# A change to a kernel

A Trainium2 kernel in raw Bass. Each change is traced through the code before it is run; then its result is given, and at the end why.

## The inputs

From the reference program:

~~~python
kernel_name = 'mk_decoder_postln_d4_seqx_r4_c4b520'
~~~

The reference program's inputs, by name, type and shape:

~~~text
x: float32 [8, 256, 256]
ctx_1024: float32 [8, 77, 256]
L0_attn_qkv_w: float32 [256, 768]
L0_attn_qkv_b: float32 [768]
L0_attn_w1_write: float32 [256, 64]
L0_attn_w2_write: float32 [256, 64]
L0_attn_w1_read: float32 [256, 64]
L0_attn_w2_read: float32 [256, 64]
L0_attn_kv_geo_w: float32 [256, 512]
L0_attn_out_w: float32 [256, 256]
L0_attn_out_b: float32 [256]
L0_attn_kv_gate: float32 []
L0_attn_mem_scale: float32 [16]
L0_attn_decay_logits: float32 [16]
L0_xattn_ln1_w: float32 [256]
L0_xattn_ln1_b: float32 [256]
L0_xattn_ln2_w: float32 [256]
L0_xattn_ln2_b: float32 [256]
L0_xattn_Wq: float32 [256, 1024]
L0_xattn_Wkv: float32 [256, 2048]
L0_xattn_Wo: float32 [1024, 256]
L0_ffn_router_w: float32 [256, 8]
L0_ffn_w1: float32 [8, 256, 256]
L0_ffn_w2: float32 [8, 256, 256]
L0_ffn_shared_gate_up: float32 [256, 512]
L0_ffn_shared_down: float32 [256, 256]
L0_ffn_shared_gate_w: float32 [256, 1]
L1_attn_Wq: float32 [256, 256]
L1_attn_bq: float32 [256]
L1_attn_Wk: float32 [256, 256]
L1_attn_bk: float32 [256]
L1_attn_Wv: float32 [256, 256]
L1_attn_bv: float32 [256]
L1_xattn_ln1_g: float32 [256]
L1_xattn_ln1_b: float32 [256]
L1_xattn_ln2_g: float32 [256]
L1_xattn_ln2_b: float32 [256]
L1_xattn_Wq: float32 [256, 1024]
L1_xattn_Wkv: float32 [256, 2048]
L1_xattn_Wo: float32 [1024, 256]
L1_ffn_expert_sel: float32 [16, 256]
L1_ffn_keys: float32 [16, 256, 64]
L1_ffn_values: float32 [16, 64, 256]
L1_ffn_route_scale: float32 [1]
L2_attn_Wq_w: float32 [256, 256]
L2_attn_Wq_b: float32 [256]
L2_attn_Wk_w: float32 [256, 256]
L2_attn_Wk_b: float32 [256]
L2_attn_Wv_w: float32 [256, 256]
L2_attn_Wv_b: float32 [256]
L2_attn_Wo_w: float32 [256, 256]
L2_attn_Wo_b: float32 [256]
L2_xattn_Wq: float32 [256, 256]
L2_xattn_bq: float32 [256]
L2_xattn_Wk: float32 [256, 256]
L2_xattn_bk: float32 [256]
L2_xattn_Wv: float32 [256, 256]
L2_xattn_bv: float32 [256]
L2_xattn_Wp: float32 [256, 256]
L2_xattn_bp: float32 [256]
L2_ffn_rhs: float32 [256, 256]
L3_attn_W_in: float32 [1024, 256]
L3_attn_b_in: float32 [1024]
L3_attn_W_gate: float32 [512, 256]
L3_attn_b_gate: float32 [512]
L3_attn_W_out: float32 [256, 512]
L3_attn_b_out: float32 [256]
L3_attn_A_log: float32 [512, 16]
L3_attn_B_mat: float32 [512, 16]
L3_attn_C_mat: float32 [512, 16]
L3_attn_D_vec: float32 [512]
L3_xattn_Wq: float32 [256, 256]
L3_xattn_bq: float32 [256]
L3_xattn_Wk: float32 [256, 256]
L3_xattn_bk: float32 [256]
L3_xattn_Wv: float32 [256, 256]
L3_xattn_bv: float32 [256]
L3_xattn_Wo: float32 [256, 256]
L3_xattn_bo: float32 [256]
L3_ffn_gate_w: float32 [256, 8]
L3_ffn_w1: float32 [8, 256, 1024]
L3_ffn_w2: float32 [8, 1024, 256]
~~~

## The kernel

This version passes the check below. Parts that the changes do not touch are left out, as marked.

~~~python
from contextlib import ExitStack
import numpy as np
import concourse.bass as bass
from concourse import mybir
F32 = mybir.dt.float32
BF16 = mybir.dt.bfloat16
I32 = mybir.dt.int32
U32 = mybir.dt.uint32
ALU = mybir.AluOpType
ACT = mybir.ActivationFunctionType
AX = mybir.AxisListType
P = 128
B = 8
T = 256
D = 256
C = D // P
TT = T // P
N = B * T
H = 16
HU = 4
HT = P // 16
LW = P // H
CTX = 77
EPS = 1e-5
MASKED = -1e30
BANK = 512
# ... lines 27 to 31 left out
XK = CTX + T
# ... lines 33 to 49 left out
CONST = columns([("ident", 128), ("causal", 128), ("causal_t", 128), ("block", 128), ("tri", 128), ("ones", 128),
# ... lines 51 to 55 left out
PACK = [
# ... lines 57 to 73 left out
def part(image, table, name, chunks=None):
    at, n = table[name]
    v = image[:, at:at + n]
    return v.rearrange("p (c n) -> p c n", c=chunks) if chunks else v
def tail_dve(nc, S, dve, meanwhile=None):
# ... lines 79 to 82 left out
        last = nc.vector.bn_aggr(S.mv[:, tt, :], S.bst[:, tt, :])
# ... lines 84 to 91 left out
        last = nc.vector.tensor_scalar(S.yn[:, tt, :], S.ysb[:, tt, :], S.mv[:, tt, 0:1], S.rstd[:, tt:tt + 1],
                                       ALU.subtract, ALU.mult)
# ... lines 94 to 115 left out
def tail_act(nc, S, act, slot, b):
# ... lines 117 to 119 left out
    nc.scalar.activation(S.x_t[:, :, bass.ds(b * T, T)],
                         S.O[:, slot, :].rearrange("p (c t) -> p c t", c=C), ACT.Copy).then_inc(S.o_free[slot], 1)
def pool_residual(nc, S, pool, b, bias=None):
# ... lines 123 to 131 left out
def dve_output(nc, S, dve, slot, meanwhile=None):
# ... lines 133 to 140 left out
def sync_x(nc, S, sp, b):
    sp.wait_ge(S.xc_free, 1)
    sp.sem_inc(S.xc_free, -1)
    sp.dma_start(S.xc[:, :, 1:1 + T], S.x_t[:, :, bass.ds(b * T, T)]).then_inc(S.xc_ready, 16)
def prefetch(nc, S, sp, k):
    if k < len(PACK):
        n = sum(w for _, w in PACK[k].values())
        sp.dma_start(S.arena[k % 2][:, 0:n], S.packs[k]).then_inc(S.weights_ready[k], 16)
def pe_units(nc, S, pe, n_units, scores, transposes, product, o_slot, beside):
    for u in range(n_units + 1):
# ... lines 151 to 165 stand in the diff
    dve.wait_ge(S.s_full, 1)
    dve.sem_inc(S.s_full, -1)
    row_max(u).then_inc(S.max_ready, 1)
def dve_units(nc, S, dve, n_units, row_max, evacuate, normalise, beside):
# ... lines 170 to 173 left out
    for u in range(n_units):
# ... lines 175 to 178 left out
        dve.wait_ge(S.t_full, 1)
        dve.sem_inc(S.t_full, -1)
        evacuate(u).then_inc(S.pt_ready, 1)
        if u in beside:
            beside[u]()
    norm(n_units - 1)
def act_exps(S, act, exps, u):
# ... lines 186 to 191 stand in the diff
    NU = len(units)
    key_tiles = 1 if cross else TT
    kn = CTX if cross else P
    def key_range(qt):
        if cross:
            return [0]
        if mask == "block":
            return [qt]
        return list(range(qt + 1)) if mask == "causal" else list(range(TT))
    def o_slot(u):
        return (1 + u) % 2
    with ExitStack() as ctx:
        def sb(name, shape, dt=F32):
            return ctx.enter_context(nc.sbuf_tensor(f"{name}_{k}", shape, dt))
        q_t = sb("q_t", [P, C, T])
# ... lines 207 to 218 stand in the diff
            line = sb("line", [P, TT, 2, H, 6])
            norm2 = sb("norm2", [P, TT, 2, H])
            line_pad = sb("line_pad", [P, TT, 2, H, LW])
            kv = sb("kv", [P, TT, 2, H, DH16])
# ... lines 223 to 229 left out
        src = cc if cross else S.xc[:, :, 1:1 + T]
        block = ctx.enter_context(nc.Block())
        @block.sync
        def _(sp):
            prefetch(nc, S, sp, k + 1)
            with sp.Fori(0, B) as b:
                sync_x(nc, S, sp, b)
                if cross:
                    sp.dma_start(cc[:], S.ctx_t[:, :, bass.ds(b * CTX, CTX)]).then_inc(S.xc_ready, 16)
            sp.wait_ge(S.xc_free, 1)
        @block.tensor
        def _(pe):
# ... lines 242 to 246 left out
            def transposed(dst, w, x):
                for t in range(C):
                    for c in range(C):
                        last = nc.tensor.matmul(dst[:, t * T:t * T + x.shape[2]], w[:, c, t * P:(t + 1) * P], x[:, c, :],
                                                start=(c == 0), stop=(c == C - 1))
                return last
# ... lines 253 to 256 left out
            def scores(u):
                qt, g = units[u]
                keys = key_range(qt)
# ... lines 260 to 265 left out
                if mask is not None:
                    for at, t, m in heads_of(u):
                        last = nc.tensor.matmul(S.R[:, u % 2, at].rearrange("p (t n) -> p t n", t=m)[:, :, n - P:n], S.ident_b,
# ... lines 269 to 287 stand in the diff
                qt, g = units[u]
                keys = key_range(qt)
                if u == NU - 1:
                    pe.sem_inc(S.t_free[0], 1)
                    pe.sem_inc(S.t_free[1], 1)
# ... lines 293 to 299 stand in the diff
                pe.wait_ge(S.xc_ready, 32 if cross else 16)
                pe.sem_inc(S.xc_ready, -(32 if cross else 16))
# ... lines 302 to 318 stand in the diff
                rd, wr1, wr2 = (part(W, TB, name, C) for name in ("read", "write1", "write2"))
                slot = (1 + tt) % 2
# ... lines 321 to 365 left out
            def gated_keys_transposed():
                pe.wait_ge(S.k_nat_ready, 1)
                pe.sem_inc(S.k_nat_ready, -1)
                for c in range(C):
# ... lines 370 to 374 left out
                    last.then_inc(S.k_full, 1)
# ... lines 376 to 381 left out
            def first_scores():
                pe.wait_ge(S.r_free[0], 1)
# ... lines 384 to 395 stand in the diff
                for qt in range(TT):
                    for c in range(C):
# ... lines 398 to 403 stand in the diff
                    for c in range(C):
                        last = nc.tensor.matmul(S.O[:, 0, qt * D:(qt + 1) * D], attn_t[:, qt, c, :], wo[:, c, :],
                                                start=(c == 0), stop=(c == C - 1))
                last.then_inc(S.y_full, 1)
            if geometry:
                beside = {NU - 2: queries, NU - 1: lambda: coordinates(0), NU: lambda: (coordinates(1), naturals())}
# ... lines 410 to 412 left out
                naturals()
                lines_transposed()
# ... lines 415 to 428 stand in the diff
                    incidences()
                    gated_keys_transposed()
# ... lines 431 to 438 left out
        def _(act):
            act.wait_ge(S.weights_ready[k], 16)
            def exps(u):
                n = len(key_range(units[u][0])) * kn
                for t in range(HU):
# ... lines 444 to 449 stand in the diff
                act.sem_inc(S.setup_dve, -1)
                nc.scalar.activation(log_decay[:], log_decay[:], ACT.Ln)
                act.drain()
                for h in range(H):
                    last = nc.scalar.activation(decay_w[:, h, :], part(S.const, CONST, "steps"), ACT.Exp,
                                                scale=log_decay[:, h:h + 1])
                last.then_inc(S.setup_act, 1)
            def coordinates_naturals():
# ... lines 458 to 465 left out
                for tt in range(TT):
# ... lines 467 to 469 left out
                    nc.scalar.activation(geo[:, tt, :, :, :].rearrange("p a h d -> p (a h d)"),
                                         S.R[:, slot, BANK:2 * BANK], ACT.Copy).then_inc(S.r_free[slot], 1)
            def lines_transposed():
                act.wait_ge(S.lr_full, 1)
                act.sem_inc(S.lr_full, -1)
                nc.scalar.activation(lines_read[:], S.T[:, 1, 0:T], ACT.Copy).then_inc(S.t_free[1], 1)
            def incidences():
                for u, (qt, g) in enumerate(units):
# ... lines 478 to 482 left out
                    nc.scalar.activation(inc2[:, u % 2, 0:HU * n], S.R[:, (1 + u) % 2, 0:HU * n], ACT.Square)\
                        .then_inc(S.r_free[(1 + u) % 2], 1)
                    act.drain().then_inc(S.inc_ready, 1)
# ... lines 486 to 491 stand in the diff
                    act.sem_inc(S.at_full, -1)
                    nc.scalar.activation(attn_t[:].rearrange("p q c t -> p (q c t)"), S.O[:, 1, :], ACT.Copy)\
                        .then_inc(S.o_free[1], 1)
            if geometry:
# ... lines 496 to 505 stand in the diff
                    lines_transposed()
                    tail_act(nc, S, act, 1, b)
                    incidences()
# ... lines 509 to 518 stand in the diff
                act.wait_ge(S.inc_free, 2)
                act.sem_inc(S.inc_free, -2)
        @block.vector
        def _(dve):
# ... lines 523 to 525 left out
            def row_max(u):
                n = len(key_range(units[u][0])) * kn
                return nc.vector.tensor_reduce(neg_max[:, u % 2, :],
                                               S.R[:, u % 2, 0:HU * n].rearrange("p (t n) -> p t n", t=HU),
# ... lines 530 to 536 stand in the diff
                nc.vector.reciprocal(rec[:, u % 2, :], o[:, :, DH16])
                dve.drain()
                nc.vector.tensor_tensor(attn[:, qt, g * HU * DH16:(g + 1) * HU * DH16].rearrange("p (t d) -> p t d", t=HU),
                                        o[:, :, 0:DH16], rec[:, u % 2, :].unsqueeze(2).to_broadcast([P, 4, DH16]), ALU.mult)\
                    .then_inc(S.o_free[o_slot(u)], 1)
            if geometry:
# ... lines 543 to 549 left out
                nc.vector.tensor_scalar(log_decay[:], log_decay[:], 2.0 ** -63, None, ALU.max).then_inc(S.setup_dve, 1)
# ... lines 551 to 555 left out
            def queries():
                dve.wait_ge(S.q_full, 1)
                dve.sem_inc(S.q_full, -1)
                for t in range(C):
                    last = nc.vector.tensor_scalar(q_t[:, t, :], S.R[:, 0, t * T:(t + 1) * T], bq[:, t:t + 1], scale,
                                                   ALU.add, ALU.mult)
                last.then_inc(S.r_free[0], 1)
            own = part(S.const, CONST, "head").unsqueeze(2).to_broadcast([P, HT, key_tiles * kn])
# ... lines 564 to 575 stand in the diff
                    dve.sem_inc(S.k_full, -1)
                    nc.vector.tensor_tensor(k_own[:, c, :, :], S.T[:, c, 0:T].unsqueeze(1).to_broadcast([P, HT, T]), own, ALU.mult)\
                        .then_inc(S.t_free[c], 1)
            def values():
                dve.wait_ge(S.v_full, 1)
                dve.sem_inc(S.v_full, -1)
                dve.sem_inc(S.xc_free, 1)
# ... lines 583 to 591 stand in the diff
                    dve.wait_ge(S.nat_full, 1)
                    dve.sem_inc(S.nat_full, -1)
                    nc.vector.tensor_tensor(kv[:, tt, :, :, :].rearrange("p a h d -> p (a h d)"), S.R[:, slot, 0:BANK],
                                            part(W, TB, "nat_b"), ALU.add).then_inc(S.nat_geo, 1)
                dve.sem_inc(S.xc_free, 1)
# ... lines 597 to 661 left out
            def output(meanwhile=None):
                if out:
                    dve_output(nc, S, dve, 0, meanwhile)
                else:
                    dve.drain()
                    dve.wait_ge(S.xres_ready, 1)
                    dve.sem_inc(S.xres_ready, -1)
                    nc.vector.tensor_tensor(S.ysb[:], attn[:], S.xres[:], ALU.add)
                    dve.drain().then_inc(S.xres_free, 1)
                    tail_dve(nc, S, dve, meanwhile)
            def first_maxima():
                dve_maxima(S, dve, row_max, 0)
            queries()
            if geometry:
                naturals()
                unit_lines()
# ... lines 678 to 683 stand in the diff
            with dve.Fori(0, B - 1):
                dve_units(nc, S, dve, NU, row_max, evacuate, normalise, {NU - 2: queries})
                if geometry:
                    naturals()
                    output(unit_lines)
                    gates()
# ... lines 690 to 697 stand in the diff
        @block.gpsimd
        def _(pool):
            pool.wait_ge(S.weights_ready[k], 16)
            def roots():
                if geometry:
# ... lines 703 to 705 left out
                    nc.gpsimd.tensor_tensor(flat, flat, part(S.const, CONST, "half"), ALU.pow).then_inc(S.norm_root, 1)
            bias = part(W, TB, "bo") if out else None
# ... lines 708 to 716 left out
def perceiver(nc, S, k):
    W, TB = S.arena[k % 2], PACK[k]
    HP = H // 2
    units = [(qt, hp) for qt in range(TT) for hp in range(HP)]
    NU = len(units)
    LATENTS = 4
    KC = [(0, P, CTX), (1, P, CTX + P), (2, CTX, 0)]
# ... lines 724 to 726 left out
    with ExitStack() as ctx:
        def sb(name, shape, dt=F32):
            return ctx.enter_context(nc.sbuf_tensor(f"{name}_{k}", shape, dt))
# ... lines 730 to 739 left out
        prob = sb("prob", [P, 2, 2, XK])
        prob_t = sb("prob_t", [P, 2, 2, 3, P])
# ... lines 742 to 747 left out
        def _(sp):
# ... lines 749 to 751 left out
            with sp.Fori(0, B) as b:
                sp.wait_ge(S.ctx_nt_ready, 1)
                sp.sem_inc(S.ctx_nt_ready, -1)
                sp.dma_start(keys_in[:, :, 0:CTX], ctx_nt[:, :, bass.ds(b * CTX, CTX)]).then_inc(S.xc_ready, 16)
# ... lines 756 to 758 left out
        def _(pe):
# ... lines 760 to 769 left out
            def scores(u):
                qt, hp = units[u]
                for i in range(2):
                    last = nc.tensor.matmul(S.R[:, u % 2, i * BANK:i * BANK + XK],
# ... lines 774 to 790 stand in the diff
                if u == NU - 1:
# ... lines 792 to 798 left out
            def latents():
                pe.wait_ge(S.lat_ready, 1)
                pe.sem_inc(S.lat_ready, -1)
                for tt in range(TT):
                    pe.wait_ge(S.o_free[tt], 1)
                    pe.sem_inc(S.o_free[tt], -1)
                    for c in range(C):
                        last = nc.tensor.transpose(S.O[:, tt, c * P:(c + 1) * P], lat[:, tt, c * P:(c + 1) * P], S.ident)
                    last.then_inc(S.lt_full, 1)
            def queries(j):
                if j == 0:
                    pe.wait_ge(S.lat_t_ready, 1)
                    pe.sem_inc(S.lat_t_ready, -1)
                pe.wait_ge(S.r_free[j], 1)
                pe.sem_inc(S.r_free[j], -1)
                for i in range(4):
                    for c in range(C):
# ... lines 816 to 825 stand in the diff
                        for c in range(C):
# ... lines 827 to 832 stand in the diff
                    for hv in range(2):
                        for c in range(C):
                            last = nc.tensor.matmul(S.R[0:n, kc % 2, hv * BANK:(hv + 1) * BANK], keys_in[:, c, first:first + n],
                                                    wkv[:, c, XI + hv * BANK:XI + (hv + 1) * BANK], start=(c == 0), stop=(c == C - 1))
                    last.then_inc(S.v_full, 1)
            def attention_transposed():
                pe.wait_ge(S.o_free[0], 1)
                pe.sem_inc(S.o_free[0], -1)
                pe.wait_ge(S.o_free[1], 1)
                pe.sem_inc(S.o_free[1], -1)
                for j in range(4):
                    pe.wait_ge(S.t_free[j % 2], 1)
                    pe.sem_inc(S.t_free[j % 2], -1)
                    for c in range(2):
                        for qt in range(TT):
# ... lines 848 to 861 stand in the diff
                                                start=(c == 0), stop=(c == XI // P - 1))
                last.then_inc(S.y_full, 1)
            def first_scores():
# ... lines 865 to 868 left out
                pe.wait_ge(S.k_sb, 1)
# ... lines 870 to 887 stand in the diff
        def _(act):
# ... lines 889 to 896 left out
            def exps(u):
                for i in range(2):
# ... lines 899 to 904 stand in the diff
                    act.sem_inc(S.lt_full, -1)
                    nc.scalar.activation(keys_in[:, :, CTX + tt * P:CTX + (tt + 1) * P],
# ... lines 907 to 920 stand in the diff
                    act.sem_inc(S.at_full, -1)
# ... lines 922 to 940 stand in the diff
        def _(dve):
# ... lines 942 to 957 left out
            for op, name in ((ALU.mult, "ctx_w"), (ALU.add, "ctx_b")):
                dve.drain()
                for t, n in LC:
                    last = nc.vector.tensor_tensor(ctx_n[0:n, t, :], ctx_n[0:n, t, :], part(W, TB, name)[0:n, :], op)
            last.then_inc(S.ctx_norm_ready, 1)
            def row_max(u):
                return nc.vector.tensor_reduce(neg_max[:, u % 2, :],
# ... lines 965 to 972 stand in the diff
                nc.vector.reciprocal(rec[:, u % 2, :], o[:, :, XD])
# ... lines 974 to 986 left out
            def latents(b):
                dve.wait_ge(S.ln_rstd, 1)
                dve.sem_inc(S.ln_rstd, -1)
                for tt in range(TT):
                    last = nc.vector.tensor_scalar(lat[:, tt, :], S.x_nat[:, bass.ds(b * TT + tt, 1), :].rearrange("p a d -> p (a d)"),
                                                   S.mv[:, tt, 0:1], S.rstd[:, tt:tt + 1], ALU.subtract, ALU.mult)
                for op, name in ((ALU.mult, "lat_w"), (ALU.add, "lat_b")):
                    dve.drain()
                    last = nc.vector.tensor_tensor(lat[:], lat[:], part(W, TB, name).unsqueeze(1).to_broadcast([P, TT, D]), op)
                last.then_inc(S.lat_ready, 1)
            def queries(j):
                dve.wait_ge(S.q_full, 1)
                dve.sem_inc(S.q_full, -1)
                nc.vector.tensor_scalar(q_t[:, 4 * j:4 * j + 4, :].rearrange("p i t -> p (i t)"), S.R[:, j, :],
                                        XD ** -0.5, None, ALU.mult).then_inc(S.r_free[j], 1)
            def values():
                for kc, n, first in KC:
                    dve.wait_ge(S.v_full, 1)
                    dve.sem_inc(S.v_full, -1)
                    nc.vector.tensor_copy(v[0:n, kc, :, 0:XD], S.R[0:n, kc % 2, :].rearrange("p (h d) -> p h d", h=H))\
                        .then_inc(S.r_free[kc % 2], 1)
                dve.sem_inc(S.ctx_nt_ready, 1)
            def output(b, meanwhile=None):
                dve.wait_ge(S.y_full, 1)
                dve.sem_inc(S.y_full, -1)
                nc.vector.tensor_tensor(S.ysb[:], S.O[:, 0, :].rearrange("p (t d) -> p t d", t=TT), x_of(b), ALU.add)\
                    .then_inc(S.o_free[0], 1)
                dve.drain()
                tail_dve(nc, S, dve, meanwhile)
# ... lines 1016 to 1019 left out
            values()
            dve_maxima(S, dve, row_max, 0)
            with dve.Fori(0, B - 1) as b:
# ... lines 1023 to 1030 stand in the diff
        def _(pool):
            pool.wait_ge(S.weights_ready[k], 16)
# ... lines 1033 to 1036 left out
            nc.gpsimd.tensor_tensor(crs[:], crs[:], part(S.const, CONST, "neg_half")[:, 0:len(LC)], ALU.pow).then_inc(S.ctx_rstd, 1)
# ... lines 1038 to 1058 left out
def moe_silu(nc, S, k):
    W, TB = S.arena[k % 2], PACK[k]
    E, FC = 8, 2
    with ExitStack() as ctx:
        def sb(name, shape, dt=F32):
            return ctx.enter_context(nc.sbuf_tensor(f"{name}_{k}", shape, dt))
        prob = sb("prob", [P, TT, E])
# ... lines 1066 to 1078 left out
        def _(sp):
# ... lines 1080 to 1082 left out
            sp.wait_ge(S.xc_free, 1)
        @block.tensor
        def _(pe):
# ... lines 1086 to 1102 left out
            with pe.Fori(0, B) as b:
                pe.wait_ge(S.xc_ready, 16)
                pe.sem_inc(S.xc_ready, -16)
# ... lines 1106 to 1138 left out
        def _(act):
            act.wait_ge(S.weights_ready[k], 16)
            with act.Fori(0, B) as b:
# ... lines 1142 to 1148 left out
                for e in range(E + 1):
                    act.wait_ge(S.h_full, 1)
                    act.sem_inc(S.h_full, -1)
                    if e < E:
# ... lines 1153 to 1155 left out
                        nc.scalar.activation(hid[:, e % 2, :], S.R[:, e % 2, 0:FC * T], ACT.Silu).then_inc(S.r_free[e % 2], 1)
                        act.drain().then_inc(S.h_ready, 1)
                    else:
                        nc.scalar.activation(sg[:], S.R[:, e % 2, 0:FC * T], ACT.Silu).then_inc(S.r_free[e % 2], 1)
# ... lines 1160 to 1164 left out
        def _(dve):
            with dve.Fori(0, B) as b:
# ... lines 1167 to 1184 left out
                def add(slot, scale):
# ... lines 1186 to 1213 left out
def moe_relu(nc, S, k):
    W, TB = S.arena[k % 2], PACK[k]
    E, EH, CHOSEN = 16, 64, 4
    HC = E * EH // P
    with ExitStack() as ctx:
        def sb(name, shape, dt=F32):
            return ctx.enter_context(nc.sbuf_tensor(f"{name}_{k}", shape, dt))
        prob = sb("prob", [P, TT, E])
# ... lines 1222 to 1237 left out
        def _(pe):
            keys, values, sel = part(W, TB, "keys", C), part(W, TB, "values", HC), part(W, TB, "sel", C)
# ... lines 1240 to 1338 left out
def int8_product(nc, S, k):
    W, TB = S.arena[k % 2], PACK[k]
    with ExitStack() as ctx:
        def sb(name, shape, dt=F32):
            return ctx.enter_context(nc.sbuf_tensor(f"{name}_{k}", shape, dt))
# ... lines 1344 to 1446 left out
def selective_scan(nc, S, k):
    W, TB = S.arena[k % 2], PACK[k]
# ... lines 1449 to 1452 left out
    with ExitStack() as ctx:
        def sb(name, shape, dt=F32):
            return ctx.enter_context(nc.sbuf_tensor(f"{name}_{k}", shape, dt))
# ... lines 1456 to 1530 left out
        def _(act):
            with act.Fori(0, CT) as ct:
# ... lines 1533 to 1553 left out
                for n in range(NS):
                    act.wait_ge(S.decay_free, 1)
                    act.sem_inc(S.decay_free, -1)
                    nc.scalar.activation(decay[:, n % 2, :].rearrange("p (b t) -> p b t", b=B)[:, :, 1:T],
                                         delta[:].rearrange("p (b t) -> p b t", b=B)[:, :, 1:T], ACT.Exp,
                                         scale=neg_a[:, n:n + 1]).then_inc(S.decay_ready, 1)
# ... lines 1560 to 1618 left out
def moe_capacity(nc, S, k, out):
    W, TB = S.arena[k % 2], PACK[k]
    FC = F3 // P
    ROWS = [(0, P), (1, P), (2, CAP - 2 * P)]
    with ExitStack() as ctx:
        def sb(name, shape, dt=F32):
            return ctx.enter_context(nc.sbuf_tensor(f"{name}_{k}", shape, dt))
# ... lines 1626 to 1628 left out
        prob = sb("prob", [P, TT, E3])
# ... lines 1630 to 1633 left out
        before = sb("before", [P, TT + 1, E3])
# ... lines 1635 to 1799 left out
        def _(dve):
# ... lines 1801 to 1804 left out
            with dve.Fori(0, B) as b:
                dve.wait_ge(S.q_full, 1)
                dve.sem_inc(S.q_full, -1)
                dve.sem_inc(S.xc_free, 1)
# ... lines 1809 to 1921 left out
def decoder(nc, dram, layers=range(12)):
    with ExitStack() as ctx:
        S = Shared()
        def sb(name, shape, dt=F32):
            return ctx.enter_context(nc.sbuf_tensor(name, shape, dt))
        def sem(name):
            return ctx.enter_context(nc.semaphore(name))
        def sems(name, n=2):
            return [sem(f"{name}{i}") for i in range(n)]
        S.s_full = sem("s_full")
# ... lines 1932 to 1941 stand in the diff
        S.y_full = sem("y_full")
        S.at_full = sem("at_full")
        S.yt_full = sem("yt_full")
        S.ln_stat = sem("ln_stat")
        S.ln_rstd = sem("ln_rstd")
        S.yn_ready_pe = sem("yn_ready_pe")
        S.yn_ready_pool = sem("yn_ready_pool")
        S.yn_free = sem("yn_free")
        S.xres_ready = sem("xres_ready")
        S.xres_free = sem("xres_free")
        S.xc_ready = sem("xc_ready")
        S.xc_free = sem("xc_free")
        S.setup_act = sem("setup_act")
        S.setup_dve = sem("setup_dve")
        S.lines_full = sem("lines_full")
        S.nat_full = sem("nat_full")
        S.line_ready = sem("line_ready")
        S.lt_full = sem("lt_full")
        S.inc_full = sem("inc_full")
        S.k_nat_ready = sem("k_nat_ready")
        S.lr_full = sem("lr_full")
        S.lines_sb = sem("lines_sb")
        S.nat_geo = sem("nat_geo")
        S.inc_free = sem("inc_free")
        S.inc_ready = sem("inc_ready")
        S.mem_ready = sem("mem_ready")
        S.gate_exp = sem("gate_exp")
        S.norm_sum = sem("norm_sum")
        S.norm_root = sem("norm_root")
        S.ctx_ready = sem("ctx_ready")
        S.ctx_stat = sem("ctx_stat")
        S.ctx_rstd = sem("ctx_rstd")
        S.ctx_norm_ready = sem("ctx_norm_ready")
        S.ctx_nt_ready = sem("ctx_nt_ready")
        S.lat_ready = sem("lat_ready")
        S.lat_t_ready = sem("lat_t_ready")
        S.k_sb = sem("k_sb")
        S.hid_free = sem("hid_free")
        S.h_ready = sem("h_ready")
        S.sg_ready = sem("sg_ready")
        S.sh_ready = sem("sh_ready")
        S.scan_w = sem("scan_w")
        S.scan_w_pe = sem("scan_w_pe")
        S.scan_w_act = sem("scan_w_act")
        S.scan_w_pool = sem("scan_w_pool")
        S.scan_w_free = sem("scan_w_free")
        S.diag_ready = sem("diag_ready")
        S.state_ready = sem("state_ready")
        S.state_used = sem("state_used")
        S.xp_ready = sem("xp_ready")
        S.decay_ready = sem("decay_ready")
        S.decay_free = sem("decay_free")
        S.zeros_ready = sem("zeros_ready")
        S.slots_clear = sem("slots_clear")
        S.to_ready = sem("to_ready")
        S.to_free = sem("to_free")
        S.scattered = sem("scattered")
        S.dispatched = sem("dispatched")
        S.combined = sem("combined")
        S.gathered = sem("gathered")
        S.ye_free = sem("ye_free")
        S.ye_ready = sem("ye_ready")
        S.out_stored = sem("out_stored")
        S.r_free = sems("r_free")
        S.t_free = sems("t_free")
        S.o_free = sems("o_free")
        S.ew_ready = sems("ew_ready")
        S.ew_free = sems("ew_free")
        S.xe_ready = sems("xe_ready")
        S.xe_free = sems("xe_free")
        S.ye_stored = sems("ye_stored")
        S.weights_ready = sems("weights_ready", len(PACK))
        loaded = ctx.enter_context(nc.semaphore("loaded"))
        set_up = ctx.enter_context(nc.semaphore("set_up"))
        S.x_nat = sb("x_nat", [P, B * TT, D])
        S.x_t = sb("x_t", [P, C, N])
        S.ctx_t = sb("ctx_t", [P, C, B * CTX])
        S.const = sb("const", [P, sum(n for _, n in CONST.values())])
        S.masks = sb("masks", [P, 2, P], BF16)
        ident_b = sb("ident_b", [P, P], BF16)
        S.arena = [sb(f"arena{i}", [P, W_COLS]) for i in range(2)]
        S.xc = sb("xc", [P, C, 1 + T])
        S.xres = sb("xres", [P, TT, D])
        S.ysb = sb("ysb", [P, TT, D])
        S.yn = sb("yn", [P, TT, D])
        S.bst = sb("bst", [P, TT, 6])
        S.mv = sb("mv", [P, TT, 2])
        S.rstd = sb("rstd", [P, TT])
        S.ident = part(S.const, CONST, "ident")
        S.ident_b = ident_b[:]
        S.R = ctx.enter_context(nc.psum_tensor("R", [P, 2, 2 * BANK], F32))
        S.T = ctx.enter_context(nc.psum_tensor("T", [P, 2, BANK], F32))
        S.O = ctx.enter_context(nc.psum_tensor("O", [P, 2, BANK], F32))
        S.packs = [dram[f"pack{i}"] for i in range(len(PACK))]
        S.ctx_dram, S.scan_dram, S.w1_dram, S.w2_dram = dram["ctx"], dram["scan"], dram["w1"], dram["w2"]
        S.xe_dram = nc.dram_tensor("slots_in", (E3 * CAP + N, D), F32, kind="Internal").ap()
        S.ye_dram = nc.dram_tensor("slots_out", (E3 * CAP + 1, D), F32, kind="Internal").ap()
        with nc.Block() as block:
            @block.sync
            def _(sp):
                sp.dma_start(S.const[:], dram["const"]).then_inc(loaded, 16)
# ... lines 2043 to 2049 left out
                sp.sem_inc(S.xc_free, 1)
# ... lines 2051 to 2083 left out
def pack_inputs(i):
# ... lines 2085 to 2095 left out
    def mha(wq, bq, wk, bk, wv, bv, wo=None, bo=None):
# ... lines 2097 to 2141 left out
    const = cat(np.eye(P), np.where(j <= p, 0, MASKED), np.where(p <= j, 0, MASKED), np.where(p // 64 == j // 64, 0, MASKED),
# ... lines 2143 to 2160 left out
~~~

## The check

Each version is built for the chip and then run in the instruction-level simulator with its race detector on. The run must end, and the outputs must be finite and agree with the reference within bounds. A version can fail by a data race, a semaphore race, a deadlock, NaN or inf, wrong values, a read of memory that it has not written, or a refusal by the build. The simulator fills memory that was never written with NaN and refuses most reads of bytes that still belong to an earlier tile.

## Change 1, to the kernel above

~~~diff
--- before.py
+++ after.py
@@ -151,15 +151,16 @@
         if 1 <= u < n_units - 1:
             scores(u + 1).then_inc(S.s_full, 1)
         if u >= 1:
-            pe.wait_ge(S.pt_ready, 1)
-            pe.sem_inc(S.pt_ready, -1)
+            pe.wait_ge(S.pt_ready, 2)
+            pe.sem_inc(S.pt_ready, -2)
             pe.wait_ge(S.o_free[o_slot(u - 1)], 1)
             pe.sem_inc(S.o_free[o_slot(u - 1)], -1)
             product(u - 1).then_inc(S.o_full, 1)
         if u < n_units:
             pe.wait_ge(S.p_ready, 1)
             pe.sem_inc(S.p_ready, -1)
-            transposes(u).then_inc(S.t_full, 1)
+            transposes(u, 0).then_inc(S.t_full, 1)
+            transposes(u, 1).then_inc(S.t_full_act, 1)
         if u in beside:
             beside[u]()
 def dve_maxima(S, dve, row_max, u):
@@ -186,6 +187,15 @@
     act.wait_ge(S.max_ready, 1)
     act.sem_inc(S.max_ready, -1)
     exps(u).then_inc(S.p_ready, 1)
+def act_units(nc, S, act, n_units, exps, evacuate, beside):
+    for u in range(n_units):
+        if u >= 1:
+            act_exps(S, act, exps, u)
+        act.wait_ge(S.t_full_act, 1)
+        act.sem_inc(S.t_full_act, -1)
+        evacuate(u).then_inc(S.pt_ready, 1)
+        if u in beside:
+            beside[u]()
 def attention16(nc, S, k, scale, mask=None, cross=False, out=True, geometry=False):
     W, TB = S.arena[k % 2], PACK[k]
     units = [(qt, g) for qt in range(TT) for g in range(H // HU)]
@@ -207,12 +217,13 @@
         k_own = sb("k_own", [P, C, HT, key_tiles * kn])
         v = sb("v", [P, key_tiles, H, VA16])
         prob = sb("prob", [P, 2, HU * T])
-        prob_t = sb("prob_t", [P, 2, TT, HU, P])
+        prob_t = sb("prob_t", [P, 2, 2, TT, HU // 2, P])
         neg_max = sb("neg_max", [P, 2, 4])
         rec = sb("rec", [P, 2, 4])
         attn = sb("attn", [P, TT, D])
         attn_t = sb("attn_t", [P, TT, C, P])
         cc = sb("cc", [P, C, CTX]) if cross else None
+        bk_own = None if geometry else sb("bk_own", [P, HT])
         if geometry:
             lines = sb("lines", [P, TT, 2, 2, 192])
             prods = sb("prods", [P, TT, 2, 2, 96])
@@ -269,19 +280,19 @@
                                                 (causal if mask == "causal" else blocked).unsqueeze(1).to_broadcast([P, m, P]),
                                                 start=False, stop=True, skip_group_check=True)
                 return last
-            def transposes(u):
+            def transposes(u, half):
                 qt, g = units[u]
-                if u == 0:
+                if u == 0 and half == 0:
                     pe.wait_ge(S.t_free[0], 1)
                     pe.sem_inc(S.t_free[0], -1)
                     pe.wait_ge(S.t_free[1], 1)
                     pe.sem_inc(S.t_free[1], -1)
-                if u >= NU - 2:
+                if u >= NU - 2 and half == 0:
                     pe.sem_inc(S.r_free[u % 2], 1)
                 n = len(key_range(qt)) * kn
                 for i in range(len(key_range(qt))):
-                    for t in range(HU):
-                        last = nc.tensor.transpose(S.T[0:kn, i, t * P:(t + 1) * P],
+                    for t in range(2 * half, 2 * half + 2):
+                        last = nc.tensor.transpose(S.T[0:kn, half, (2 * i + t % 2) * P:(2 * i + t % 2 + 1) * P],
                                                    prob[:, u % 2, t * n + i * kn:t * n + (i + 1) * kn], S.ident)
                 return last
             def product(u):
@@ -293,7 +304,7 @@
                 for t in range(4):
                     for i, key in enumerate(keys):
                         last = nc.tensor.matmul(S.O[:, o_slot(u), t * VA16:(t + 1) * VA16],
-                                                prob_t[0:kn, u % 2, i, t, :], v[0:kn, key, g * HU + t, :],
+                                                prob_t[0:kn, u % 2, t // 2, i, t % 2, :], v[0:kn, key, g * HU + t, :],
                                                 start=(i == 0), stop=(i == len(keys) - 1))
                 return last
             def queries():
@@ -302,17 +313,22 @@
                 pe.wait_ge(S.r_free[0], 1)
                 pe.sem_inc(S.r_free[0], -1)
                 transposed(S.R[:, 0, :], wq, S.xc[:, :, 1:1 + T]).then_inc(S.q_full, 1)
-            def keys():
-                pe.wait_ge(S.r_free[1], 1)
-                pe.sem_inc(S.r_free[1], -1)
-                transposed(S.R[:, 1, :], part(W, TB, "wk", C), src).then_inc(S.k_full, 1)
+            def keys(t):
+                if t == 0:
+                    pe.wait_ge(S.r_free[1], 1)
+                    pe.sem_inc(S.r_free[1], -1)
+                wk = part(W, TB, "wk", C)
+                for c in range(C):
+                    last = nc.tensor.matmul(S.R[:, 1, t * BANK:t * BANK + key_tiles * kn], wk[:, c, t * P:(t + 1) * P], src[:, c, :],
+                                            start=(c == 0), stop=(c == C - 1))
+                last.then_inc(S.k_full if t == 0 else S.k_full_act, 1)
             def values():
-                pe.wait_ge(S.o_free[0], 1)
-                pe.sem_inc(S.o_free[0], -1)
+                pe.wait_ge(S.t_free[0], 1)
+                pe.sem_inc(S.t_free[0], -1)
                 wv = part(W, TB, "wv", C)
                 for i in range(key_tiles):
                     for c in range(C):
-                        last = nc.tensor.matmul(S.O[0:kn, 0, i * D:(i + 1) * D], src[:, c, i * kn:(i + 1) * kn],
+                        last = nc.tensor.matmul(S.T[0:kn, 0, i * D:(i + 1) * D], src[:, c, i * kn:(i + 1) * kn],
                                                 wv[:, c, :], start=(c == 0), stop=(c == C - 1))
                 last.then_inc(S.v_full, 1)
             def coordinates(tt):
@@ -384,12 +400,17 @@
                 pe.sem_inc(S.r_free[0], -1)
                 pe.wait_ge(S.r_free[1], 1)
                 pe.sem_inc(S.r_free[1], -1)
+                if not geometry:
+                    pe.wait_ge(S.k_sb, 1)
+                    pe.sem_inc(S.k_sb, -1)
                 scores(0).then_inc(S.s_full, 1)
                 scores(1).then_inc(S.s_full, 1)
-            def output():
+            def output(amid=None):
                 pe.wait_ge(S.o_free[1], 1)
                 pe.sem_inc(S.o_free[1], -1)
                 if not out:
+                    if amid:
+                        amid()
                     return
                 pe.wait_ge(S.o_free[0], 1)
                 pe.sem_inc(S.o_free[0], -1)
@@ -398,6 +419,8 @@
                         last = nc.tensor.transpose(S.O[:, 1, (qt * C + c) * P:(qt * C + c + 1) * P],
                                                    attn[:, qt, c * P:(c + 1) * P], S.ident)
                 last.then_inc(S.at_full, 1)
+                if amid:
+                    amid()
                 pe.wait_ge(S.o_free[1], 1)
                 pe.sem_inc(S.o_free[1], -1)
                 for qt in range(TT):
@@ -415,14 +438,15 @@
                 incidences()
                 gated_keys_transposed()
             else:
-                beside = {NU - 2: queries, NU - 1: keys, NU: values}
+                beside = {NU - 2: queries, NU - 1: lambda: keys(0), NU: values}
                 queries()
-                keys()
+                keys(0)
+                keys(1)
                 values()
             first_scores()
             with pe.Fori(0, B - 1):
                 pe_units(nc, S, pe, NU, scores, transposes, product, o_slot, beside)
-                output()
+                output(None if geometry else lambda: keys(1))
                 if geometry:
                     lines_transposed()
                     tail_pe(nc, S, pe, 1)
@@ -444,6 +468,10 @@
                     last = nc.scalar.activation(prob[:, u % 2, t * n:(t + 1) * n], S.R[:, u % 2, t * n:(t + 1) * n], ACT.Exp,
                                                 bias=neg_max[:, u % 2, t:t + 1])
                 return last
+            def evacuate(u):
+                n = len(key_range(units[u][0]))
+                return nc.scalar.activation(prob_t[0:kn, u % 2, 1, 0:n, :, :].rearrange("p i t q -> p (i t q)"),
+                                            S.T[0:kn, 1, 0:2 * n * P], ACT.Copy)
             if geometry:
                 nc.scalar.activation(log_decay[:], part(W, TB, "decay"), ACT.Exp, scale=-1.0).then_inc(S.setup_act, 1)
                 act.wait_ge(S.setup_dve, 1)
@@ -486,6 +514,13 @@
                 act.wait_ge(S.mem_ready, 1)
                 act.sem_inc(S.mem_ready, -1)
                 nc.scalar.activation(mem[:], mem[:], ACT.Exp, scale=-1.0).then_inc(S.gate_exp, 1)
+            def keys():
+                act.wait_ge(S.k_full_act, 1)
+                act.sem_inc(S.k_full_act, -1)
+                for h in range(HT):
+                    nc.scalar.activation(k_own[:, 1, h, :], S.R[:, 1, BANK:BANK + key_tiles * kn], ACT.Identity,
+                                         bias=bk_own[:, h:h + 1], scale=part(S.const, CONST, "head")[:, h:h + 1])
+                act.drain().then_inc(S.k_sb, 1)
             def attention_transposed():
                 if out:
                     act.wait_ge(S.at_full, 1)
@@ -496,10 +531,13 @@
                 coordinates_naturals()
                 lines_transposed()
                 incidences()
+            else:
+                act.wait_ge(S.setup_dve, 1)
+                act.sem_inc(S.setup_dve, -1)
+                keys()
             act_exps(S, act, exps, 0)
             with act.Fori(0, B - 1) as b:
-                for u in range(1, NU):
-                    act_exps(S, act, exps, u)
+                act_units(nc, S, act, NU, exps, evacuate, {})
                 if geometry:
                     coordinates_naturals()
                     attention_transposed()
@@ -509,10 +547,10 @@
                     act_exps(S, act, exps, 0)
                 else:
                     attention_transposed()
+                    keys()
                     act_exps(S, act, exps, 0)
                     tail_act(nc, S, act, 1, b)
-            for u in range(1, NU):
-                act_exps(S, act, exps, u)
+            act_units(nc, S, act, NU, exps, evacuate, {})
             attention_transposed()
             tail_act(nc, S, act, 1, B - 1)
             if geometry:
@@ -530,7 +568,7 @@
                                                AX.X, ALU.max, negate=True)
             def evacuate(u):
                 n = len(key_range(units[u][0]))
-                return nc.vector.tensor_copy(prob_t[0:kn, u % 2, 0:n, :, :].rearrange("p i t q -> p i (t q)"), S.T[0:kn, 0:n, :])
+                return nc.vector.tensor_copy(prob_t[0:kn, u % 2, 0, 0:n, :, :].rearrange("p i t q -> p (i t q)"), S.T[0:kn, 0, 0:2 * n * P])
             def normalise(u):
                 qt, g = units[u]
                 o = S.O[:, o_slot(u), 0:4 * VA16].rearrange("p (t d) -> p t d", t=4)
@@ -564,12 +602,9 @@
             def keys():
                 dve.wait_ge(S.k_full, 1)
                 dve.sem_inc(S.k_full, -1)
-                bk = part(W, TB, "bk")
-                for c in range(C):
-                    last = nc.vector.scalar_tensor_tensor(
-                        k_own[:, c, :, :], S.R[:, 1, c * T:c * T + key_tiles * kn].unsqueeze(1).to_broadcast([P, HT, key_tiles * kn]),
-                        bk[:, c:c + 1], own, ALU.add, ALU.mult)
-                last.then_inc(S.r_free[1], 1)
+                nc.vector.scalar_tensor_tensor(
+                    k_own[:, 0, :, :], S.R[:, 1, 0:key_tiles * kn].unsqueeze(1).to_broadcast([P, HT, key_tiles * kn]),
+                    part(W, TB, "bk")[:, 0:1], own, ALU.add, ALU.mult).then_inc(S.r_free[1], 1)
             def gated_keys():
                 for c in range(C):
                     dve.wait_ge(S.k_full, 1)
@@ -583,9 +618,9 @@
                 bv = part(W, TB, "bv").rearrange("p (h d) -> p h d", h=H)
                 for i in range(key_tiles):
                     last = nc.vector.tensor_tensor(v[0:kn, i, :, 0:DH16],
-                                                   S.O[0:kn, 0, i * D:(i + 1) * D].rearrange("p (h d) -> p h d", h=H),
+                                                   S.T[0:kn, 0, i * D:(i + 1) * D].rearrange("p (h d) -> p h d", h=H),
                                                    bv[0:kn], ALU.add)
-                last.then_inc(S.o_free[0], 1)
+                last.then_inc(S.t_free[0], 1)
             def naturals():
                 for tt in range(TT):
                     slot = (1 + tt) % 2
@@ -678,6 +713,8 @@
                 gates()
                 gated_keys()
             else:
+                nc.vector.tensor_scalar(bk_own[:], part(S.const, CONST, "head"), part(W, TB, "bk")[:, 1:2], None, ALU.mult)\
+                    .then_inc(S.setup_dve, 1)
                 keys()
                 values()
             first_maxima()
@@ -690,8 +727,8 @@
                     gated_keys()
                     first_maxima()
                 else:
+                    values()
                     keys()
-                    values()
                     output(first_maxima)
             dve_units(nc, S, dve, NU, row_max, evacuate, normalise, {})
             output()
@@ -774,17 +811,16 @@
                                             q_t[XD * i:XD * (i + 1), hp, qt * P:(qt + 1) * P],
                                             k_t[XD * i:XD * (i + 1), hp, :], start=True, stop=True)
                 return last
-            def transposes(u):
-                if u == 0:
+            def transposes(u, i):
+                if u == 0 and i == 0:
                     pe.wait_ge(S.t_free[0], 1)
                     pe.sem_inc(S.t_free[0], -1)
                     pe.wait_ge(S.t_free[1], 1)
                     pe.sem_inc(S.t_free[1], -1)
-                if u >= NU - 2:
+                if u >= NU - 2 and i == 0:
                     pe.sem_inc(S.r_free[u % 2], 1)
-                for i in range(2):
-                    for c, n, first in KC:
-                        last = nc.tensor.transpose(S.T[0:n, i, c * P:(c + 1) * P], prob[:, u % 2, i, first:first + n], S.ident)
+                for c, n, first in KC:
+                    last = nc.tensor.transpose(S.T[0:n, i, c * P:(c + 1) * P], prob[:, u % 2, i, first:first + n], S.ident)
                 return last
             def product(u):
                 qt, hp = units[u]
@@ -816,10 +852,11 @@
                         last = nc.tensor.matmul(S.R[:, j, i * T:(i + 1) * T], wq[:, c, (4 * j + i) * P:(4 * j + i + 1) * P],
                                                 keys_in[:, c, CTX:XK], start=(c == 0), stop=(c == C - 1))
                 last.then_inc(S.q_full, 1)
-            def keys_values():
-                pe.wait_ge(S.xc_ready, 16)
-                pe.sem_inc(S.xc_ready, -16)
-                for j in range(4):
+            def keys(first):
+                if first == 0:
+                    pe.wait_ge(S.xc_ready, 16)
+                    pe.sem_inc(S.xc_ready, -16)
+                for j in range(first, first + 2):
                     pe.wait_ge(S.r_free[j % 2], 1)
                     pe.sem_inc(S.r_free[j % 2], -1)
                     for i in range(2):
@@ -827,6 +864,7 @@
                             last = nc.tensor.matmul(S.R[:, j % 2, i * BANK:i * BANK + XK], wkv[:, c, (2 * j + i) * P:(2 * j + i + 1) * P],
                                                     keys_in[:, c, :], start=(c == 0), stop=(c == C - 1))
                     last.then_inc(S.k_full, 1)
+            def values():
                 for kc, n, first in KC:
                     pe.wait_ge(S.r_free[kc % 2], 1)
                     pe.sem_inc(S.r_free[kc % 2], -1)
@@ -848,14 +886,13 @@
                             last = nc.tensor.transpose(S.T[:, j % 2, (c * TT + qt) * P:(c * TT + qt + 1) * P],
                                                        attn[:, qt, (2 * j + c) * P:(2 * j + c + 1) * P], S.ident)
                     last.then_inc(S.at_full, 1)
+            def output():
                 pe.wait_ge(S.t_free[0], 1)
                 pe.sem_inc(S.t_free[0], -1)
                 pe.wait_ge(S.t_free[1], 1)
                 pe.sem_inc(S.t_free[1], -1)
                 pe.sem_inc(S.t_free[0], 1)
                 pe.sem_inc(S.t_free[1], 1)
-            def output():
-                attention_transposed()
                 for qt in range(TT):
                     for c in range(XI // P):
                         last = nc.tensor.matmul(S.O[:, 0, qt * D:(qt + 1) * D], attn_t[:, c, qt * P:(qt + 1) * P], wo[:, c, :],
@@ -870,18 +907,24 @@
                 pe.sem_inc(S.k_sb, -1)
                 scores(0).then_inc(S.s_full, 1)
                 scores(1).then_inc(S.s_full, 1)
-            beside = {LATENTS + 2: latents, NU - 2: lambda: queries(0), NU - 1: lambda: queries(1), NU: keys_values}
+            beside = {LATENTS + 2: latents, NU - 2: lambda: queries(0), NU - 1: lambda: queries(1), NU: lambda: keys(0)}
             latents()
             queries(0)
             queries(1)
-            keys_values()
+            keys(0)
+            keys(2)
+            values()
             first_scores()
             with pe.Fori(0, B - 1):
                 pe_units(nc, S, pe, NU, scores, transposes, product, o_slot, beside)
+                attention_transposed()
+                keys(2)
                 output()
+                values()
                 first_scores()
                 tail_pe(nc, S, pe, 1)
             pe_units(nc, S, pe, NU, scores, transposes, product, o_slot, {})
+            attention_transposed()
             output()
             tail_pe(nc, S, pe, 1)
         @block.scalar
@@ -899,6 +942,9 @@
                     last = nc.scalar.activation(prob[:, u % 2, i, :], S.R[:, u % 2, i * BANK:i * BANK + XK], ACT.Exp,
                                                 bias=neg_max[:, u % 2, i:i + 1])
                 return last
+            def evacuate(u):
+                nc.scalar.activation(prob_t[:, u % 2, 1, 0:2, :].rearrange("p c q -> p (c q)"), S.T[:, 1, 0:2 * P], ACT.Copy)
+                return nc.scalar.activation(prob_t[0:CTX, u % 2, 1, 2, :], S.T[0:CTX, 1, 2 * P:3 * P], ACT.Copy)
             def latents():
                 for tt in range(TT):
                     act.wait_ge(S.lt_full, 1)
@@ -907,14 +953,15 @@
                                          S.O[:, tt, 0:2 * P].rearrange("p (c t) -> p c t", c=C), ACT.Copy)\
                         .then_inc(S.o_free[tt], 1)
                 act.drain().then_inc(S.lat_t_ready, 1)
-            def keys():
-                for j in range(4):
+            def keys(first):
+                for j in range(first, first + 2):
                     act.wait_ge(S.k_full, 1)
                     act.sem_inc(S.k_full, -1)
                     nc.scalar.activation(k_t[:, 2 * j:2 * j + 2, :],
                                          S.R[:, j % 2, :].rearrange("p (i n) -> p i n", i=2)[:, :, 0:XK], ACT.Copy)\
                         .then_inc(S.r_free[j % 2], 1)
-                act.drain().then_inc(S.k_sb, 1)
+                if first:
+                    act.drain().then_inc(S.k_sb, 1)
             def attention_transposed():
                 for j in range(4):
                     act.wait_ge(S.at_full, 1)
@@ -922,19 +969,17 @@
                     nc.scalar.activation(attn_t[:, 2 * j:2 * j + 2, :], S.T[:, j % 2, :].rearrange("p (c t) -> p c t", c=2),
                                          ACT.Copy).then_inc(S.t_free[j % 2], 1)
             latents()
-            keys()
+            keys(0)
+            keys(2)
             act_exps(S, act, exps, 0)
             with act.Fori(0, B - 1) as b:
-                for u in range(1, NU):
-                    act_exps(S, act, exps, u)
-                    if u == LATENTS + 3:
-                        latents()
-                keys()
+                act_units(nc, S, act, NU, exps, evacuate, {LATENTS + 2: latents})
+                keys(0)
                 attention_transposed()
+                keys(2)
                 act_exps(S, act, exps, 0)
                 tail_act(nc, S, act, 1, b)
-            for u in range(1, NU):
-                act_exps(S, act, exps, u)
+            act_units(nc, S, act, NU, exps, evacuate, {})
             attention_transposed()
             tail_act(nc, S, act, 1, B - 1)
         @block.vector
@@ -965,8 +1010,8 @@
                                                S.R[:, u % 2, :].rearrange("p (i n) -> p i n", i=2)[:, :, 0:XK],
                                                AX.X, ALU.max, negate=True)
             def evacuate(u):
-                nc.vector.tensor_copy(prob_t[:, u % 2, :, 0:2, :].rearrange("p i c q -> p i (c q)"), S.T[:, :, 0:2 * P])
-                return nc.vector.tensor_copy(prob_t[0:CTX, u % 2, :, 2, :], S.T[0:CTX, :, 2 * P:3 * P])
+                nc.vector.tensor_copy(prob_t[:, u % 2, 0, 0:2, :].rearrange("p c q -> p (c q)"), S.T[:, 0, 0:2 * P])
+                return nc.vector.tensor_copy(prob_t[0:CTX, u % 2, 0, 2, :], S.T[0:CTX, 0, 2 * P:3 * P])
             def normalise(u):
                 qt, hp = units[u]
                 o = S.O[:, o_slot(u), 0:2 * VA64].rearrange("p (i d) -> p i d", i=2)
@@ -1023,8 +1068,8 @@
                 dve_units(nc, S, dve, NU, row_max, evacuate, normalise,
                           {LATENTS: lambda: latent_statistics(b + 1), LATENTS + 1: lambda: latents(b + 1),
                            NU - 2: lambda: queries(0), NU - 1: lambda: queries(1)})
-                values()
-                output(b, lambda: dve_maxima(S, dve, row_max, 0))
+                output(b, values)
+                dve_maxima(S, dve, row_max, 0)
             dve_units(nc, S, dve, NU, row_max, evacuate, normalise, {})
             output(B - 1)
         @block.gpsimd
@@ -1932,10 +1977,12 @@
         S.max_ready = sem("max_ready")
         S.p_ready = sem("p_ready")
         S.t_full = sem("t_full")
+        S.t_full_act = sem("t_full_act")
         S.pt_ready = sem("pt_ready")
         S.o_full = sem("o_full")
         S.q_full = sem("q_full")
         S.k_full = sem("k_full")
+        S.k_full_act = sem("k_full_act")
         S.v_full = sem("v_full")
         S.h_full = sem("h_full")
         S.h_full_up = sem("h_full_up")
~~~

### Trace

1. Hunks in order.
- `pe_units`: `pt_ready` wait becomes 2. Transposes are split into half 0 (`t_full`) and half 1 (`t_full_act`).
- `act_units` is new: exps, wait `t_full_act`, evacuate, inc `pt_ready`.
- attention16 buffers: `prob_t` is reshaped to [P,2,2,TT,2,P] (same size); `bk_own` [P,8] is added.
- attention16 PE `transposes`/`product`: half h lands in bank `S.T[:,h]`.
- attention16 PE `keys(t)`: writes bank t of `S.R[:,1]` and signals `k_full` or `k_full_act`.
- attention16 PE `values`: moves from `S.O[0]` to `S.T[0]` with `t_free[0]`.
- `first_scores` waits `k_sb`. `output(amid)` runs `keys(1)` in the loop.
- attention16 ACT: evacuate, `keys()`, a `setup_dve` wait.
- attention16 DVE: evacuate of half 0, `keys` of chunk 0, `values` from T, `bk_own` setup; loop order is values, then keys.
- perceiver: the same split; `keys(0)`, `keys(2)` and `values` are separated; `attention_transposed` is taken out of `output`; DVE `values` becomes the meanwhile of `output`.
- decoder: two semaphores, `t_full_act` and `k_full_act`.

2. Can two increments of one engine satisfy `pe.wait_ge(S.pt_ready, 2)`? At u=0 PE issues transposes(0), halves 0 and 1. DVE adds 1 and ACT adds 1. At u=1 PE waits for 2 and subtracts 2, then issues transposes(1). DVE's evacuate(1) needs `t_full` from transposes(1), which comes after that wait. So the value is at most 2, one increment from each engine. The last trip, u=NU, takes the pair of NU-1.

3. T banks. Half 0 writes T bank 0, read only by DVE; half 1 writes T bank 1, read only by ACT. For two key tiles the columns are (2i + t%2)*128, reaching 512, which is one bank. Transposes(u) follows the wait of 2 for u-1, so both evacuations have finished. The `prob_t` order is (i, t%2, q), and product reads `[t // 2, i, t % 2]`: it matches. With one key, `0:1` and 256 columns are used on both sides. In the cross case kn=77 rows are written and read.

4. Does `prob` get overwritten early? exps(u+1) needs max(u+1), which needs scores(u+1), issued on PE after transposes(u-1). Matmuls complete in program order, so `s_full` for scores(u+1) shows that both halves of transposes(u-1) have read the slot.

5. Deadlock in the ACT order: exps(0) precedes the loop, then evac(0), exps(1), evac(1). PE needs p_ready(1) only before transposes(1), and pt_ready of unit 0 before that; ACT provides them in that order. scores(1) is already out from `first_scores`. The cycle advances.

6. ACT `keys()`: `bias=bk_own[:, h]`, `scale=head[:, h]`, Identity: head*(x)+head*bk, equal to the old (x+bk)*head. `bk_own` is written by DVE with `.then_inc(S.setup_dve, 1)`, and ACT waits on it. The PSUM read is bank 1 of `S.R[:,1]`, while DVE reads bank 0 of that slot. scores(1) waits `r_free[1]` (DVE) and `k_sb` (ACT, after a drain).

7. Attention `r_free[1]`: transposes(NU-1, 0) increments, keys(0) takes, DVE keys increments, first_scores takes. keys(1) has no wait of its own, but p_ready(NU-1) was taken first, so exps and maxima over that bank are finished.

8. T and O for values: product(NU-1) increments both `t_free`; values takes `t_free[0]`, DVE values returns it, and transposes(0) takes both. `o_free[0]` is now returned by normalise alone and taken by `output` or by the next product. That balances.

9. Who still reads `S.xc` when it is released? PE `keys(t)` reads `src[:, c, :]`, with `src = cc if cross else S.xc[:, :, 1:1 + T]`. Release is in DVE `values`: `dve.wait_ge(S.v_full, 1)`, `dve.sem_inc(S.v_full, -1)`, `dve.sem_inc(S.xc_free, 1)`. The SP loop's `sync_x` waits only `xc_free`, takes it, and starts the DMA into `S.xc[:, :, 1:1 + T]`; for cross another DMA then fills `cc`.

10. Prologue: PE does queries, keys(0), keys(1), values. `v_full` is on the last values matmul, and matmuls complete in order, so all xc reads are complete at the release. That trip is safe.

11. First loop trip: `beside = {NU-2: queries, NU-1: keys(0), NU: values}`, NU=8. queries takes `xc_ready` for batch 1. At u=8 values issues and signals `v_full`. Only afterwards does `output(lambda: keys(1))` run: it waits `o_free[1]`; when out, it also waits `o_free[0]`, issues the attn transposes and signals `at_full`; then it calls `amid()`. These matmuls read batch 1 from xc.

12. DVE meanwhile finishes norm(7) and calls `values()` first. On `v_full` it adds 1 to `xc_free`. SP then starts batch 2 into xc. Does anything hold SP or DVE until keys(1)? DVE's `k_full` wait comes after values and concerns keys(0). `k_full_act` goes to ACT only. keys(1) waits on nothing from SP, and SP waits on nothing after it. The PE read and the DMA write of the same xc bytes are therefore unordered.

13. The before version issued both chunks of keys at NU-1, ahead of values, so `v_full` covered them. Moving chunk 1 behind values lost that cover. The DMA write exists for batches 2 to 7, so the trips b=0 to 5 are exposed. Only the last loop trip, with batch 7 in xc, has no following load. In cross layers the same holds for `cc`.

14. Could DMA latency hide it? Latency is no order, and between a read by PE and a load that SP issues a race detector needs a semaphore path or a draining barrier. The values might even come out right, but the pair stays unordered.

15. Perceiver: keys(0), attention_transposed, keys(2), output, values on PE; ACT does keys(0), attention_transposed, keys(2), in the same order. `ctx_nt_ready` is given after the last `v_full`, and values comes after keys(2), so `keys_in[:, :, 0:CTX]` is safe there. k_full values pair with `r_free[j%2]`. DVE values runs as meanwhile in `tail_dve`; PE values precedes `first_scores` and `tail_pe`, and nothing printed makes it wait on DVE's tail.

16. Perceiver latents on ACT now follow evac(6), before exps(7). PE latents follows transposes(6) and needs `lat_ready` and both `o_free`, from DVE work that the printed lines do not tie to exps(7). The inside of `dve_units` is left out; no cycle shows.

17. Weighing: the protocol counts balance, and no build refusal or hang appears. The fault that stands is the release of `S.xc` (or `cc`) through `v_full` before keys(1) reads it, on every schedule in the first loop trip of a non-geometry attention16 layer. The forecast is a data race between PE's keys(1) and SP's next load.

Verdict before the run: it fails with a data race (chance of passing: 5 in 100).

### Result

The version failed with a data race.

~~~text
RaceCondition: Single-core race (core 0)
WRITE(xc) without proper synchronization with prior op READ(xc) which is PE instruction #4657, but this WRITE is only synchronized with PE instructions through #4656. The current op is SDMA packets on HWDGE queue of SP (qSPDynamicHW) engines 0,1,2,3,4,5,6,7,8,9,10,11,12,13,14,15 (#40 on engine 0).
Prior Instruction I-4163 :  PE Matmult out=[dt.float32@R_set+1536:[[2048, 128], [1, 256]]] in=[dt.float32@xc_set+1:[[514, 128], [1, 256]], dt.float32@arena1_set+640:[[9984, 128], [1, 128]]] start_tensor_calc=True stop_tensor_calc=False tile_size=(128, 128) tile_position=(0, 0) 
Current Instruction I-3969 :  SP DMACopy out=[dt.float32@xc_set+1:[[514, 128], [257, 2], [1, 256]]] in=[dt.float32@x_t_set:R[SP_tmp_3967][[4096, 128], [2048, 2], [1, 256]]] queue=qSPDynamicHW mode=Copy oob_is_err=True cce_op=AluOpType.bypass single_packet=False ant_dge_precooked=False  update:S[xc_ready]+=16
~~~

## Trying a fix

Steps 9 to 13 found this: READ #4657 into R_set+1536 is the first matmul of `keys(1)`; SP's xc write is covered only through #4656. The release must follow that last read, for `cc` too: ACT gives `xc_free` after `k_full_act`, with `values` ahead in the prologue.

~~~diff
--- before.py
+++ after.py
@@ -442,6 +442,6 @@
                 queries()
                 keys(0)
+                values()
                 keys(1)
-                values()
             first_scores()
             with pe.Fori(0, B - 1):
@@ -518,4 +518,5 @@
                 act.wait_ge(S.k_full_act, 1)
                 act.sem_inc(S.k_full_act, -1)
+                act.sem_inc(S.xc_free, 1)
                 for h in range(HT):
                     nc.scalar.activation(k_own[:, 1, h, :], S.R[:, 1, BANK:BANK + key_tiles * kn], ACT.Identity,
@@ -615,5 +616,4 @@
                 dve.wait_ge(S.v_full, 1)
                 dve.sem_inc(S.v_full, -1)
-                dve.sem_inc(S.xc_free, 1)
                 bv = part(W, TB, "bv").rearrange("p (h d) -> p h d", h=H)
                 for i in range(key_tiles):
~~~

`keys(1)` is now the last reader of `xc` and `cc` in the prologue and in each trip, so its `k_full_act` covers queries, keys and values before SP is released. The count stays one release per batch, B in all. ACT reaches `keys()` without needing the next load, so no cycle appears. The remaining risk is a second fault in the perceiver, whose `tail_dve` order rests on lines left out. Chance of passing: 84 in 100.

The patched version passed the check.

The run confirms that the race is gone and that nothing hidden behind it shows in the simulator; the patched version was not run on a chip. The patch cures the fault and keeps the split. The next load no longer overlaps `keys(1)`; in the loop it also waits for the PE work that `output` issues before `keys(1)` and until ACT has issued `attention_transposed`, which precedes its `keys()`, though not until that activation has completed. The perceiver's order, which the forecast doubted over left-out lines, passed with the rest. The three edits were tested together, so none is proven alone.

## Why change 1 failed

A load that another engine issues may overwrite a buffer that a compute engine reads only when a semaphore path or a draining barrier leads to it from that engine's last read. PE completes matmuls in program order, so an increment on one matmul covers that matmul and those before it, and none after it. Before the change both key chunks stood ahead of `values`, and `v_full` covered them. The rule comes from the code's semaphores and the message. The Trainium skill's architecture page says engines synchronize only through semaphores, so a chip could read the next batch's activations; whether its timing would do so was not run.

The trace in hindsight. The forecast was right, and steps 9 to 13 decided it. The exposed trips, b = 0 to 5, recount correctly: trip b holds batch b + 1, and batches 2 to 7 are loaded over it.

Step 8 is false in "`o_free[0]` is now returned by normalise alone". In layers with `out`, PE's `output` takes `o_free[0]` after normalise(7), and product(1) takes it again. A second return is therefore needed; it likely belongs to `dve_output(nc, S, dve, 0, ...)`, whose body is left out.

Step 15 is false in "nothing printed makes it wait on DVE's tail". PE's `values` takes `r_free[0]` for kc = 0 and again for kc = 2, and the printed return between the two takes is the copy in DVE's `values`, which runs inside `tail_dve`. PE therefore waits for the part of `tail_dve` that precedes `meanwhile`; those lines are left out, and only the pass of the patched version shows that no cycle closes there.

Step 16 rested partly on left-out lines of `dve_units`. The patched version's pass settles in the simulator its doubt about a cycle, and also the `pt_ready` pairing, the T-bank split and the perceiver's new order, all of which that version keeps.

To carry over. When part of a consumer's reads of a buffer is moved later, check that the next write to the buffer is still ordered after every read of the old contents, usually through the semaphore that releases the buffer, in the prologue and in the loop alike.
